# A change to a kernel

A Trainium2 kernel in raw Bass. Each change is traced through the code before it is run; then its result is given, and at the end why.

## The inputs

From the reference program:

~~~python
kernel_name = 'mk_seq_preln_d1_jaxref_r8_5cc6df'
_drawn_inputs = setup_inputs
def setup_inputs(seed: int=0):
    np.random.seed(seed)
    _w = jnp.asarray
    def _L0_attn_setup():
        import jax, jax.numpy as jnp
        import numpy as np
        HEADS = 16
        DIM_HEAD = 64
        ROT_DIM = 32
        SCALE = DIM_HEAD ** (-0.5)
        def _rope(x):
            n = x.shape[2]
            inv_freq = 1.0 / 10000.0 ** (jnp.arange(0, ROT_DIM, 2, dtype=jnp.float32) / ROT_DIM)
            ang = jnp.arange(n, dtype=jnp.float32)[:, None] * inv_freq[None, :]
            cos, sin = (jnp.cos(ang), jnp.sin(ang))
            x_rot, x_pass = (x[..., :ROT_DIM], x[..., ROT_DIM:])
            x1 = x_rot[..., 0::2]
            x2 = x_rot[..., 1::2]
            y1 = x1 * cos - x2 * sin
            y2 = x2 * cos + x1 * sin
            y = jnp.stack([y1, y2], axis=-1).reshape(x_rot.shape)
            return jnp.concatenate([y, x_pass], axis=-1)
        key = jax.random.key(seed)
        ks = jax.random.split(key, 5)
        b, n, d = (4, 256, 128)
        inner = HEADS * DIM_HEAD
        return {'queries': jax.random.normal(ks[0], (b, n, d), jnp.float32), 'Wq': jax.random.normal(ks[1], (d, inner), jnp.float32) * d ** (-0.5), 'Wkv': jax.random.normal(ks[2], (d, 2 * inner), jnp.float32) * d ** (-0.5), 'Wout': jax.random.normal(ks[3], (inner, d), jnp.float32) * inner ** (-0.5), 'bout': jnp.zeros((d,), jnp.float32)}
    _L0_attn_in = _L0_attn_setup()
    def _L0_ffn_setup():
        import jax, jax.numpy as jnp
        import numpy as np
        D_MODEL, D_FF, RANK = (128, 512, 32)
        B, S = (4, 512)
        key = jax.random.key(seed)
        ks = jax.random.split(key, 7)
        return {'x': jax.random.normal(ks[0], (B, S, D_MODEL), dtype=jnp.float32), 'U1': jax.random.normal(ks[1], (D_MODEL, RANK), dtype=jnp.float32) * 0.02, 'V1': jax.random.normal(ks[2], (RANK, D_FF), dtype=jnp.float32) * 0.02, 'b1': jnp.zeros((D_FF,), dtype=jnp.float32), 'U2': jax.random.normal(ks[3], (D_FF, RANK), dtype=jnp.float32) * 0.02, 'V2': jax.random.normal(ks[4], (RANK, D_MODEL), dtype=jnp.float32) * 0.02, 'b2': jnp.zeros((D_MODEL,), dtype=jnp.float32)}
    _L0_ffn_in = _L0_ffn_setup()
    _d = {'L0_attn_queries': _L0_attn_in['queries'], 'L0_attn_Wq': _L0_attn_in['Wq'], 'L0_attn_Wkv': _L0_attn_in['Wkv'], 'L0_attn_Wout': _L0_attn_in['Wout'], 'L0_attn_bout': _L0_attn_in['bout'], 'L0_ffn_U1': _L0_ffn_in['U1'], 'L0_ffn_V1': _L0_ffn_in['V1'], 'L0_ffn_b1': _L0_ffn_in['b1'], 'L0_ffn_U2': _L0_ffn_in['U2'], 'L0_ffn_V2': _L0_ffn_in['V2'], 'L0_ffn_b2': _L0_ffn_in['b2']}
    _x0 = _d['L0_attn_queries']
    _d['L0_attn_queries'] = jax.random.normal(jax.random.fold_in(jax.random.key(seed), 1), (4, 1024, 128), dtype=_x0.dtype)
    del _x0
    return _d
def setup_inputs(seed=0):
    import zlib
    import numpy as np
    out = dict(_drawn_inputs(seed))
    spreads = {'L0_attn_bout': (0.0, 0.1), 'L0_ffn_b1': (0.0, 0.8), 'L0_ffn_b2': (0.0, 0.336)}
    factors = {'L0_ffn_U1': 8.0, 'L0_ffn_V1': 8.0, 'L0_ffn_U2': 8.0, 'L0_ffn_V2': 8.0}
    for name, (base, spread) in spreads.items():
        noise = np.random.default_rng([zlib.crc32(name.encode()), seed]).standard_normal(out[name].shape)
        drawn = base * np.exp(spread * noise) if base else spread * noise
        out[name] = jnp.asarray(drawn.astype(out[name].dtype))
    for name, factor in factors.items():
        out[name] = (out[name] * factor).astype(out[name].dtype)
    return out
~~~

## The kernel

This version passes the check below. Parts that the changes do not touch are left out, as marked.

~~~python
from contextlib import ExitStack
import numpy as np
import concourse.bass as bass
from concourse import mybir
from concourse.alu_op_type import AluOpType as ALU
ACT = mybir.ActivationFunctionType
AX = mybir.AxisListType.X
F32, F16, BF16 = mybir.dt.float32, mybir.dt.float16, mybir.dt.bfloat16
B, N, D = 4, 1024, 128
HEADS, DH, ROT = 16, 64, 32
FF, RANK = 512, 32
P = 128
TILES = B * N // P
KT = N // P
GH = 4
GROUPS = B * HEADS // GH
GPB = HEADS // GH
QW = 256
SLOTS = GH * N // QW
VW = 2 * DH + 1
VP = VW + 1
WSCALE = 16.0
MSCALE = 4096.0
EXP_SCALE = DH ** -0.5 / (WSCALE * WSCALE)
EPS = 1e-5
UNITS = 16
HALF = 8
FOLDS = 4
# ... lines 29 to 39 stand in the diff
    out = []
    for k in range(SLOTS):
# ... lines 42 to 47 stand in the diff
                    out.append((k, s, kind, (chunk, half)))
            if (k, s) in MAX_AT and not (last and k == SLOTS - 1):
                out += [(k, s, "max", (MAX_AT.index((k, s)), half)) for half in range(2)]
    return out
# ... lines 52 to 55 left out
class Iteration:
    def __init__(self, i, first=False, last=False):
        self.i, self.first, self.last = i, first, last
# ... lines 59 to 62 left out
    def at(self, k, s):
# ... lines 64 to 67 left out
def build(nc, x_d, wq_d, wkv_d, wout_d, bout_d, u1_d, v1_d, b1_d, u2_d, v2_d, b2_d, rope_d, ident_d, out_d):
    with ExitStack() as ctx:
        def sb(name, shape, dt):
            return ctx.enter_context(nc.sbuf_tensor(name, shape, dt))
        def pb(name, shape, dt):
            return ctx.enter_context(nc.psum_tensor(name, shape, dt))
        def sem(name):
            return ctx.enter_context(nc.semaphore(name))
        X = sb("X", [P, TILES, D], F32)
        XT = sb("XT", [P, 2, B * N], F16)
        WQK = sb("WQK", [P, 2, 2, 3, HEADS * ROT], F16)
        WV = sb("WV", [P, 2, HEADS * DH], F16)
        WO = sb("WO", [P, HEADS * DH // P, D], F32)
        ROPE = sb("ROPE", [P, 2, N], F32)
        IDENT = sb("IDENT", [P, P], F32)
        IDENT16 = sb("IDENT16", [P, P], F16)
        BO = sb("BO", [P, D], F32)
        B2 = sb("B2", [P, D], F32)
# ... lines 86 to 94 stand in the diff
        KL1 = QK[:, :, 1, :]
        QHL = QK[:, :, 2, :]
        QHM = QK[:, :, 3, :]
        V = sb("V", [P, GH, KT * VP], F16)
        STAGE = sb("STAGE", [P, 4, 2, N], F16)
        KS, QS = STAGE[:, 0:2, :, :], STAGE[:, 2:4, :, :]
        VS = sb("VS", [P, GH, KT * VP], F16)
# ... lines 102 to 105 left out
        PR = sb("PR", [P, 4, 1024], F16)
# ... lines 107 to 110 left out
        OG = sb("OG", [P, 2, KT, P], F32)
        OT = sb("OT", [P, N], F32)
        MS = sb("MS", [P, 2, HALF // 2, N], F16)
        MN = sb("MN", [P, 2, KT], F16)
        ST = sb("ST", [P, TILES, 6], F32)
        MV = sb("MV", [P, TILES, 2], F32)
        VE = sb("VE", [P, TILES], F32)
# ... lines 118 to 129 stand in the diff
        xt_made, xt_hi, xt_lo = sem("xt_made"), sem("xt_hi"), sem("xt_lo")
        w_hi, w_lo, w_swap, set_up, bias_in = sem("w_hi"), sem("w_lo"), sem("w_swap"), sem("set_up"), sem("bias_in")
        tile_made = sem("tile_made")
        rot_read, rot_sum, rot_hi, rot_lo = sem("rot_read"), sem("rot_sum"), sem("rot_hi"), sem("rot_lo")
        pass_hi, pass_lo, v_hi, v_lo = sem("pass_hi"), sem("pass_lo"), sem("v_hi"), sem("v_lo")
        turned, added, max_row = sem("turned"), sem("added"), sem("max_row")
        handed = [sem(f"handed{h}") for h in range(GH)]
        v_handed = [sem(f"v_handed{h}") for h in range(GH)]
# ... lines 138 to 149 stand in the diff
        def freed(kind, args, it):
            if kind == "proj":
                w, c, t = args
                g = it.i + 1
                if t in ("rot", "swap"):
                    return rot_read, g * 8 + ("qk".index(w) * 2 + c) * 2 + (t == "swap") + 1
# ... lines 156 to 161 stand in the diff
            nth = (it.i * 2 - chunk) * 2 + half + 1
            return (turned if kind == "turn" else added), nth
        def before(it, n):
            if n >= 2:
                return it.tiles[n - 2][2:], it
# ... lines 167 to 172 stand in the diff
            if w == "v":
                for r in range(2):
                    rows = bass.ds(b * N + (2 * c + r) * P, P)
                    cols = bass.ds(gi * GH * DH, GH * DH)
                    for n, (xp, wp) in enumerate(((0, 0), (0, 1), (1, 0))):
                        mm = e.matmul(T[bank][:, r * 256:(r + 1) * 256], XT[:, xp, rows], WV[:, wp, cols],
                                      start=(n == 0), stop=(n == 2))
            else:
                rows, cols = bass.ds(b * N + c * 512, 512), bass.ds(gi * GH * ROT, GH * ROT)
                kind = ("rot", "swap", "pass").index(t)
                for n, (xp, wp) in enumerate(((0, 0), (0, 1), (1, 0))):
                    mm = e.matmul(T[bank][:, :], WQK[:, "qk".index(w), wp, kind, cols], XT[:, xp, rows],
                                  start=(n == 0), stop=(n == 2))
            mm.then_inc(tile_made, 1)
        def max_tile(e, head, side, half, bank):
            if half == 0:
                e.wait_ge(max_found, 2 * head + 2)
            for j in range(4):
                mm = e.matmul(T[bank][DH:DH + 1, j * P:(j + 1) * P], MN[:, side, half * 4 + j:half * 4 + j + 1],
                              IDENT16[:, :], start=True, stop=True)
            mm.then_inc(tile_made, 1)
        def turn_tile(e, chunk, half, bank):
            for j in range(4):
                mm = e.transpose(T[bank][:, j * P:(j + 1) * P], OG[:, chunk, half * 4 + j, :], IDENT[:, :])
            mm.then_inc(tile_made, 1)
        def out_tile(e, chunk, half, bank, pair):
            for j in range(4):
                q = half * 4 + j
# ... lines 201 to 206 stand in the diff
                e.wait_ge(*freed(kind0, args0, it0))
                bank = n % 2
                if kind == "proj":
# ... lines 210 to 215 stand in the diff
                    turn_tile(e, chunk, half, bank)
                else:
                    chunk, half = args
                    e.wait_ge(*freed("turn", (chunk, 1), it))
                    out_tile(e, chunk, half, bank, ((it.i - chunk) % GPB) * 2 + chunk)
        def pe_scores(e, it, k, s):
            n, h, quarter = it.slot(k), k // 4, k % 4
            if quarter == 0 and s == 0:
                e.wait_ge(max_row, (it.i * GH + h) * 2 + 2)
            wait(e, exped, 4 * n + s - 1)
            for kk in range(2):
                keys = slice((2 * s + kk) * P, (2 * s + kk + 1) * P)
                rows = slice(quarter * QW, (quarter + 1) * QW)
                e.matmul(S[s % 2][:, kk, :], KHH[:, h, keys], QHL[:, h, rows], start=True, stop=False)
                mm = e.matmul(S[s % 2][:, kk, :], KL1[0:DH + 1, h, keys], QHM[0:DH + 1, h, rows],
                              start=False, stop=True)
            mm.then_inc(scored, 1)
        def pe_values(e, n, k, s, fills):
            qt, half, h, bank = s % 2, s // 2, (k % SLOTS) // 4, k % 2
# ... lines 235 to 290 left out
        def act_rot(e, args, g):
            w, c, _ = args
            st, nth = (QS, KS)["qk".index(w)], "qk".index(w) * 2 + c
            e.wait_ge(rot_sum, g * 4 + nth + 1)
            if nth == 0:
                for h in range(GH):
                    wait(e, handed[h], HAND * g)
            e.activation(st[:, 0, 0, c * 512:(c + 1) * 512], YR[:, :], ACT.Copy).then_inc(rot_hi, 1)
        def act_max(e, head, place, half, made, bank):
# ... lines 300 to 305 stand in the diff
                if kind == "proj":
                    act_tile(e, kind, args, made, it.i + 1, bank)
                elif kind == "max":
# ... lines 309 to 314 stand in the diff
            for n, kind, args in it.back(k, s, 3):
                if kind == "proj" and args[2] == "swap":
                    act_rot(e, args, it.i + 1)
        def act_copy_out(e, n, k):
            e.wait_ge(pv_done, 2 * n + 2)
            wait(e, normed, n - 1)
            e.activation(OS[:, k % 2, :, :], O[k % 2][:, :, 0:VW], ACT.Copy).then_inc(o_copied, 1)
        def act_unit(e, u, half, place_u):
# ... lines 323 to 326 left out
            e.activation(MS[:, (place_u // HALF) % 2, q, c * 512:(c + 1) * 512], M[place_u % 2][:, :], ACT.Copy,
                         scale=-1.0 / MSCALE).then_inc(unit_copied, 1)
# ... lines 329 to 343 left out
        def dve_tile(e, kind, args, made, g, bank):
# ... lines 345 to 357 left out
            else:
                e.wait_ge(v_hi, g * 4 + c + 1)
                vs = VS[:, :, :].rearrange("p h (t v) -> p h t v", v=VP)
                for r in range(2):
                    src = T[bank][:, r * 256:(r + 1) * 256].rearrange("p (h d) -> p h d", d=DH)
                    tt = e.tensor_tensor(vs[:, :, 2 * c + r, DH:2 * DH], src, vs[:, :, 2 * c + r, 0:DH], ALU.subtract)
                tt.then_inc(v_lo, 1)
        def dve_tiles(e, it, k, s):
            for n, kind, args in it.back(k, s, 1):
# ... lines 367 to 378 stand in the diff
                e.wait_ge(unit_copied, (half + 1) * HALF)
            for level in ((0,), (1, 2), (3,))[part]:
                w = N // 2 >> level
                if level:
                    e.wait_ge(folded, half * FOLDS + level)
                e.tensor_tensor(ms[:, :, 0:w], ms[:, :, 0:w], ms[:, :, w:2 * w], ALU.min).then_inc(folded, 1)
            if part == 2:
# ... lines 386 to 388 left out
        def dve_rest(e, n, k, pair):
            buf = (2 * k + pair) % 4
            e.wait_ge(exped, 4 * n + 2 * pair + 2)
            e.tensor_tensor(PR[:, buf, :], PF[:, buf, :], PF[:, buf, :].bitcast(BF16)[:, 1:2048:2],
                            ALU.subtract).then_inc(rest_made, 1)
        def dve_slot(e, it, k):
# ... lines 395 to 400 stand in the diff
                    dve_rest(e, n, k, 0)
                for part in range(3):
                    place_u = 4 * k + s + LEAD - 2 - part
                    if place_u % HALF == HALF - 1 and not (it.last and place_u >= GH * UNITS):
                        place = place_u // HALF
                        dve_fold(e, it.i * (GH * UNITS // HALF) + place, place, part)
        def pool_sum(e, args, g):
            w, c, _ = args
            nth = g * 4 + "qk".index(w) * 2 + c
# ... lines 410 to 412 left out
        def pool_rot(e, args, g):
            w, c, _ = args
            st, nth = (QS, KS)["qk".index(w)], "qk".index(w) * 2 + c
            cols = slice(c * 512, (c + 1) * 512)
            e.wait_ge(rot_hi, g * 4 + nth + 1)
            e.tensor_tensor(st[:, 1, 0, cols], YR[:, :], st[:, 0, 0, cols], ALU.subtract).then_inc(rot_lo, 1)
        def pool_norm(e, n, k):
            h, side, q = (k % SLOTS) // 4, k % 2, (k % 4) * 2
            e.wait_ge(o_copied, n + 1)
            wait(e, normed, n)
            e.tensor_tensor(ON[:, :, :], OS[:, side, :, 0:DH], OS[:, side, :, DH:2 * DH], ALU.add).then_inc(o_sum, 1)
            e.tensor_tensor(RS[:, :, :], OS[:, side, :, 2 * DH:VW], MINUS_ONE[:, :, :], ALU.pow).then_inc(o_sum, 1)
# ... lines 425 to 430 stand in the diff
                    if kind == "proj" and args[2] == "swap":
                        pool_sum(e, args, it.i + 1)
                for n, kind, args in it.back(k, s, 4):
                    if kind == "proj" and args[2] == "swap":
                        pool_rot(e, args, it.i + 1)
                if s == 2 and (not it.first or k >= 2):
                    if k - 2 == 0 and not it.first:
                        e.wait_ge(*freed("turn", (0, 1), Iteration(it.i - 1)))
# ... lines 439 to 444 stand in the diff
                sp.dma_start(V[:, h, :], VS[:, h, :]).then_inc(v_handed[h], 16)
                return
            for t in range(2):
                top, low = slice(32 * t, 32 * t + 32), slice(DH + 32 * t, DH + 32 * t + 32)
                sp.dma_start(QK[top, h, 0:2, :], STAGE[rows, 0:2, t, :]).then_inc(handed[h], 16)
                sp.dma_start(QK[top, h, 2:4, :], STAGE[rows, 2:3, t, :].broadcast_to([32, 2, N])).then_inc(handed[h], 16)
                sp.dma_start(QK[low, h, 0:3:2, :], STAGE[rows, 0:4:3, t, :]).then_inc(handed[h], 16)
        def sp_iteration(sp, it):
            for what, h in HAND_ORDER:
# ... lines 454 to 462 left out
                else:
                    sp.wait_ge(scored, (it.i - (h == GH - 1)) * 64 + 16 * h + 16)
                hand_over(sp, what, h)
        block = ctx.enter_context(nc.Block())
        def loop(e, body):
            body(e, Iteration(0, first=True))
            with e.Fori(1, GROUPS - 1) as i:
                body(e, Iteration(i))
# ... lines 471 to 477 stand in the diff
        def _(sp):
            xr = x_d.rearrange("b (t p) d -> p (b t) d", p=P)
            sp.dma_start(X[:, 0:KT, :], xr[:, 0:KT, :]).then_inc(x_in[0], 16)
            sp.dma_start(IDENT[:, :], ident_d).then_inc(rope_in, 16)
            sp.dma_start(WRAW[:, 1:3, :], wkv_d.rearrange("p (a n) -> p a n", a=2)).then_inc(w_in, 16)
            sp.dma_start(ROPE[:, :, :], rope_d.rearrange("p (a n) -> p a n", a=2)).then_inc(rope_in, 16)
            for b in range(1, B):
                sp.dma_start(X[:, b * KT:(b + 1) * KT, :], xr[:, b * KT:(b + 1) * KT, :]).then_inc(x_in[b], 16)
# ... lines 486 to 492 left out
            for h in range(GH):
                hand_over(sp, "v", h)
            loop(sp, sp_iteration)
            for c in range(FC):
                sp.wait_ge(f_out, c + 1)
                sp.dma_start(out_d.rearrange("b (t p) d -> p (b t) d", p=P)[:, 4 * c:4 * c + 4, :],
                             X[:, 4 * c:4 * c + 4, :]).then_inc(stored, 16)
# ... lines 500 to 512 stand in the diff
            pool.memset(VS[:, :, :].rearrange("p h (t v) -> p h t v", v=VP)[:, :, :, 2 * DH:VP], WSCALE).then_inc(set_up, 1)
            pool.wait_ge(rope_in, 32)
            pool.tensor_copy(IDENT16[:, :], IDENT[:, :]).then_inc(set_up, 1)
            for w in range(2):
                pool.wait_ge(w_lo, 2 * w + 1)
                pair = WQK[:, w, :, 0, :].rearrange("p a (n e) -> p a n e", e=2)
                swap = WQK[:, w, :, 1, :].rearrange("p a (n e) -> p a n e", e=2)
                pool.tensor_scalar(swap[:, :, :, 0], pair[:, :, :, 1], -1.0, None, ALU.mult).then_inc(w_swap, 1)
                pool.tensor_copy(swap[:, :, :, 1], pair[:, :, :, 0]).then_inc(w_swap, 1)
            for args in PROJ:
                if args[2] == "pass":
# ... lines 524 to 531 stand in the diff
                    xs = X[:, b * KT + t, :]
                    tt = pool.tensor_tensor(xs, xs, BO[:, :], ALU.add)
                tt.then_inc(bias_in, 1)
            def body(e, it):
                for k in range(SLOTS):
                    pool_slot(e, it, k)
# ... lines 538 to 544 stand in the diff
            act.dma_start(BO[:, :], bout_d.rearrange("(a n) -> a n", a=1).broadcast_to([P, D])).then_inc(small_in, 16)
# ... lines 546 to 554 stand in the diff
                    for kind, d0 in ((0, 0), (2, ROT)):
                        act.activation(WQK[:, w, 0, kind, :].rearrange("p (h d) -> p h d", d=ROT),
                                       src[:, :, d0:d0 + ROT], ACT.Copy, scale=WSCALE).then_inc(w_hi, 1)
                else:
                    act.activation(WV[:, 0, :], WRAW[:, 2, :], ACT.Copy, scale=WSCALE).then_inc(w_hi, 1)
            def xt_part(c):
                act.wait_ge(xt_made, c + 1)
                act.activation(XT[:, 0, c * 512:(c + 1) * 512], S[c % 2][:, :, :].rearrange("p a b -> p (a b)"),
                               ACT.Copy).then_inc(xt_hi, 1)
# ... lines 564 to 583 left out
                    act_slot(e, it, k)
            loop(act, body)
            act_copy_out(act, END - 2, SLOTS - 2)
            act_copy_out(act, END - 1, SLOTS - 1)
# ... lines 588 to 603 stand in the diff
                pe.wait_ge(xn_made, c // 2 + 1)
                if c == 0:
                    pe.wait_ge(rope_in, 32)
                wait(pe, xt_lo, c - 1)
                for j in range(4):
                    mm = pe.transpose(S[c % 2][:, :, :].rearrange("p a b -> p (a b)")[:, j * P:(j + 1) * P],
                                      XN[:, c * 4 + j, :], IDENT[:, :])
                mm.then_inc(xt_made, 1)
            turn_x(0)
            turn_x(1)
            pe.wait_ge(xt_lo, 2)
            pe.wait_ge(w_swap, 4)
            pe.wait_ge(w_lo, 5)
            pre = Iteration(-1)
            for n, args in enumerate(PROJ):
                if n >= 2:
                    pe.wait_ge(*freed("proj", PROJ[n - 2], pre))
# ... lines 621 to 627 stand in the diff
            for u in range(LEAD):
                if u % UNITS == 0:
                    pe.wait_ge(handed[u // UNITS], HAND)
                wait(pe, unit_copied, u - 1)
                unit = u % UNITS
                pe.matmul(M[u % 2][:, :], QHL[:, u // UNITS, (unit // 2) * P:(unit // 2 + 1) * P],
                          KHH[:, u // UNITS, (unit % 2) * 512:(unit % 2 + 1) * 512],
# ... lines 635 to 639 left out
            pe.wait_ge(xt_lo, 8)
            def body(e, it):
                for k in range(SLOTS):
                    if k == 4 and it.first:
                        e.wait_ge(wo_in, 16)
                    pe_slot(e, it, k)
# ... lines 646 to 651 stand in the diff
                kind, args = lastit.tiles[half - 2][2:]
                pe.wait_ge(*freed(kind, args, lastit))
                turn_tile(pe, 1, half, half)
# ... lines 655 to 699 stand in the diff
                for t in range(t0, t1):
                    bs = dve.bn_stats(ST[:, t, :], X[:, t, :])
                bs.then_inc(s1, 1)
                dve.wait_ge(s1, base + 1)
                for t in range(t0, t1):
                    ba = dve.bn_aggr(MV[:, t, :], ST[:, t, :])
                ba.then_inc(s2, 1)
                dve.wait_ge(s2, base + 1)
                dve.tensor_scalar(VE[:, t0:t1], MV[:, t0:t1, 1], EPS, None, ALU.add).then_inc(var_eps, 1)
            def ln_apply(t0, t1, s):
                for t in range(t0, t1):
                    ts = dve.tensor_scalar(XN[:, t, :], X[:, t, :], MV[:, t, 0:1], RSTD[:, t:t + 1],
                                           ALU.subtract, ALU.mult)
                ts.then_inc(s, 1)
# ... lines 714 to 747 left out
            for half in range(2):
                for part in range(3):
                    dve_fold(dve, half, half, part)
            def body(e, it):
# ... lines 752 to 757 stand in the diff
            for half in range(2):
# ... lines 759 to 788 stand in the diff
    both = [np.tile(np.repeat(f(ang).T, 2, axis=0), (GH, 1)) for f in (np.cos, np.sin)]
    return np.ascontiguousarray(np.concatenate(both, axis=1).astype(np.float32))
ROPE_TABLE = rope_table()
IDENTITY = np.eye(P, dtype=np.float32)
_INS = ["L0_attn_queries", "L0_attn_Wq", "L0_attn_Wkv", "L0_attn_Wout", "L0_attn_bout", "L0_ffn_U1", "L0_ffn_V1",
        "L0_ffn_b1", "L0_ffn_U2", "L0_ffn_V2", "L0_ffn_b2"]
def kernel(**inputs):
# ... lines 796 to 800 left out
    args = [nc.dram_tensor(n, a.shape, mybir.dt.from_np(a.dtype), kind="ExternalInput").ap() for n, a in arrays.items()]
    args.append(nc.dram_tensor("out", (B, N, D), F32, kind="ExternalOutput").ap())
# ... lines 803 to 805 left out
~~~

## The check

Each version is built for the chip and then run in the instruction-level simulator with its race detector on. The run must end, and the outputs must be finite and agree with the reference within bounds. A version can fail by a data race, a semaphore race, a deadlock, NaN or inf, wrong values, a read of memory that it has not written, or a refusal by the build. The simulator fills memory that was never written with NaN and refuses most reads of bytes that still belong to an earlier tile.

## Change 1, to the kernel above

~~~diff
--- before.py
+++ after.py
@@ -29,11 +29,16 @@
 HAND = 6 * 16
 PV_LAG = 5
 LEAD = 24
+CHUNK = 4
+FC = TILES // CHUNK
+EARLY = (B - 1) * KT // CHUNK
 PROJ_AT = [(3, 3), (4, 0), (4, 1), (4, 3), (5, 0), (5, 1), (5, 3), (6, 0), (6, 1), (6, 3), (7, 0), (7, 3),
            (8, 0), (8, 1), (8, 3), (9, 0)]
 PROJ = [(w, c, t) for w in "qk" for c in range(2) for t in ("rot", "swap", "pass")] + [("v", c, "v") for c in range(4)]
 OUT_AT = {(4, 2): ("turn", 1, 0), (5, 2): ("turn", 1, 1), (6, 2): ("out", 1, 0), (8, 2): ("out", 1, 1),
           (12, 0): ("turn", 0, 0), (12, 2): ("turn", 0, 1), (13, 0): ("out", 0, 0), (13, 2): ("out", 0, 1)}
+TURN_X_AT = [(c + 2, 1) for c in range(EARLY)]
+DOWN_AT = [(c + 3, 0) for c in range(EARLY)]
 MAX_AT = [(3, 2), (7, 2), (11, 2), (15, 2)]
 HAND_ORDER = [("qk", 3), ("v", 3), ("qk", 0), ("qk", 1), ("v", 0), ("v", 1), ("qk", 2), ("v", 2)]
 def tiles_of(first, last):
@@ -42,6 +47,10 @@
         for s in range(4):
             if (k, s) in PROJ_AT and not last:
                 out.append((k, s, "proj", PROJ[PROJ_AT.index((k, s))]))
+            if last and (k, s) in TURN_X_AT:
+                out.append((k, s, "turn_x", TURN_X_AT.index((k, s))))
+            if last and (k, s) in DOWN_AT:
+                out.append((k, s, "down", DOWN_AT.index((k, s))))
             if (k, s) in OUT_AT:
                 kind, chunk, half = OUT_AT[k, s]
                 if not (first and chunk == 1):
@@ -86,9 +95,12 @@
         B1 = sb("B1", [P, FF // P], F32)
         B1R = sb("B1R", [FF // P, P], F32)
         U1 = sb("U1", [P, RANK], F32)
-        V1 = sb("V1", [RANK, FF], F32)
+        V1 = sb("V1", [3 * RANK, FF], F32)
         U2 = sb("U2", [P, FF // P, RANK], F32)
-        V2 = sb("V2", [RANK, D], F32)
+        V2 = sb("V2", [2 * RANK, D], F32)
+        U1P = sb("U1P", [P, 2, 3, RANK], F16)
+        V1P = sb("V1P", [3 * RANK, FF], F16)
+        U2P = sb("U2P", [P, FF // P, 2, RANK], F16)
         WRAW = sb("WRAW", [P, 3, HEADS * DH], F32)
         QK = sb("QK", [P, GH, 4, N], F16)
         KHH = QK[:, :, 0, :]
@@ -118,12 +130,16 @@
         MINUS_HALF = sb("MINUS_HALF", [P, TILES], F32)
         RSTD = sb("RSTD", [P, TILES], F32)
         XN = PF[:, :, :].rearrange("p a (t d) -> p (a t) d", d=D)
-        XT2, PT2, QT2, _ = (QK[:, h, :, :].rearrange("p a b -> p (a b)").bitcast(F32) for h in range(GH))
-        HG, HG2 = (STAGE[:, a:a + 2, :, :].rearrange("p a b c -> p (a b c)").bitcast(F32) for a in (0, 2))
+        XN2 = WRAW[:, :, :].rearrange("p a (t d) -> p (a t) d", d=D)
+        DOWN = STAGE[:, 0:2, :, :].rearrange("p a b c -> p (a b c)")
+        H = [QK[:, h, :, :].rearrange("p a b -> p (a b)").bitcast(F32) for h in range(2)]
+        HR = [QK[:, 2, 2 * a:2 * a + 2, :].rearrange("p a b -> p (a b)") for a in range(2)]
+        QT = QK[:, 3, :, :].rearrange("p a b -> p (a b)").bitcast(F32)
         S = [pb(f"S{n}", [P, 2, QW], F32) for n in range(2)]
         M = [pb(f"M{n}", [P, 512], F32) for n in range(2)]
         O = [pb(f"O{n}", [P, 2, 256], F32) for n in range(2)]
         T = [pb(f"TILE{n}", [P, 512], F32) for n in range(2)]
+        HB = [s[:, :, :].rearrange("p a b -> p (a b)") for s in S] + [m[:, :] for m in M]
         x_in = [sem(f"x_in{b}") for b in range(B)]
         w_in, wo_in, small_in, rope_in = sem("w_in"), sem("wo_in"), sem("small_in"), sem("rope_in")
         stats, aggr, var_eps, rstd, xn_made = (sem(n) for n in ("stats", "aggr", "var_eps", "rstd", "xn_made"))
@@ -138,12 +154,14 @@
         unit_made, unit_copied, folded, max_found = (sem(n) for n in ("unit_made", "unit_copied", "folded", "max_found"))
         scored, exped, rest_made = sem("scored"), sem("exped"), sem("rest_made")
         pv_done, o_copied, o_sum, normed = sem("pv_done"), sem("o_copied"), sem("o_sum"), sem("normed")
-        f_stats, f_aggr, f_xn = sem("f_stats"), sem("f_aggr"), sem("f_xn")
-        f_turn, f_xt, f_p, f_pc, f_h, f_g, f_q, f_qc, f_y, f_out = (
-            sem(f"f_{n}") for n in ("turn", "xt", "p", "pc", "h", "g", "q", "qc", "y", "out"))
-        f_bias, stored = sem("f_bias"), sem("stored")
+        f_w_hi, f_w_lo, f_stats, f_aggr, f_xn = (sem(f"f_{n}") for n in ("w_hi", "w_lo", "stats", "aggr", "xn"))
+        f_xt_hi, f_xt_lo, f_down_hi, f_down_lo = (sem(f"f_{n}") for n in ("xt_hi", "xt_lo", "down_hi", "down_lo"))
+        f_h, f_gelu, f_rest, f_q, f_qt, f_y, f_out, f_bias = (
+            sem(f"f_{n}") for n in ("h", "gelu", "rest", "q", "qt", "y", "out", "bias"))
+        stored = sem("stored")
         powers_set = sem("powers_set")
         b1_turned, b1_copied = sem("b1_turned"), sem("b1_copied")
+        SMALL = 10 * 16
         def wait(e, s, value):
             if not (isinstance(value, int) and value <= 0):
                 e.wait_ge(s, value)
@@ -156,6 +174,10 @@
                 if t == "pass":
                     return pass_lo, g * 4 + "qk".index(w) * 2 + c + 1
                 return v_lo, g * 4 + c + 1
+            if kind == "turn_x":
+                return f_xt_lo, args + 1
+            if kind == "down":
+                return f_down_lo, args + 1
             if kind == "max":
                 return max_row, (it.i * GH + 1 + args[0]) * 2 + args[1] + 1
             chunk, half = args
@@ -167,6 +189,8 @@
             if it.first:
                 return [("proj", PROJ[-2 + n]), ("max", (-1, n))][1], it
             return Iteration(it.i - 1).tiles[n - 2][2:], Iteration(it.i - 1)
+        def normalised(t):
+            return XN2[:, t, :] if t < EARLY * CHUNK else XN[:, t - EARLY * CHUNK, :]
         def proj_tile(e, args, g, bank):
             w, c, t = args
             gi, b = g % GPB, g // GPB
@@ -201,6 +225,20 @@
                 mm = e.matmul(T[bank][:, j * P:(j + 1) * P], OT[:, q * P:(q + 1) * P], WO[:, pair, :],
                               start=True, stop=True)
             mm.then_inc(tile_made, 1)
+        def turn_x_tile(e, c, bank):
+            e.wait_ge(f_xn, c + 1)
+            for j in range(CHUNK):
+                mm = e.transpose(T[bank][:, j * P:(j + 1) * P], normalised(CHUNK * c + j), IDENT[:, :])
+            mm.then_inc(tile_made, 1)
+        def down_tile(e, c, bank):
+            if c == 0:
+                e.wait_ge(f_w_lo, 5)
+            e.wait_ge(f_xt_lo, c + 1)
+            rows = slice(c * 512, (c + 1) * 512)
+            for n, (wp, xp) in enumerate(((0, 0), (1, 0), (0, 1))):
+                mm = e.matmul(T[bank][0:3 * RANK, :], U1P[:, wp, :, :].rearrange("p a r -> p (a r)"),
+                              XT[:, xp, rows], start=(n == 0), stop=(n == 2))
+            mm.then_inc(tile_made, 1)
         def pe_tiles(e, it, k, s):
             for n, kind, args in it.at(k, s):
                 (kind0, args0), it0 = before(it, n)
@@ -210,6 +248,10 @@
                     proj_tile(e, args, it.i + 1, bank)
                 elif kind == "max":
                     max_tile(e, it.i * GH + 1 + args[0], (1 + args[0]) % 2, args[1], bank)
+                elif kind == "turn_x":
+                    turn_x_tile(e, args, bank)
+                elif kind == "down":
+                    down_tile(e, args, bank)
                 elif kind == "turn":
                     chunk, half = args
                     e.wait_ge(normed, it.slot(8 if chunk == 0 else 0))
@@ -300,6 +342,16 @@
             e.wait_ge(tile_made, made)
             e.activation(QHM[DH:DH + 1, place, half * 512:(half + 1) * 512], T[bank][DH:DH + 1, :],
                          ACT.Copy).then_inc(max_row, 1)
+        def act_turn_x(e, c, made, bank):
+            e.wait_ge(tile_made, made)
+            e.activation(XT[:, 0, c * 512:(c + 1) * 512], T[bank][:, :], ACT.Copy).then_inc(f_xt_hi, 1)
+        def act_down(e, c, made, bank):
+            e.wait_ge(tile_made, made)
+            if c == 0:
+                for h in range(GH):
+                    e.wait_ge(handed[h], HAND * GROUPS)
+            e.activation(DOWN[0:3 * RANK, c * 512:(c + 1) * 512], T[bank][0:3 * RANK, :],
+                         ACT.Copy).then_inc(f_down_hi, 1)
         def act_tiles(e, it, k, s):
             for n, kind, args in it.at(k, s):
                 made, bank = it.tile0 + n + 1, n % 2
@@ -309,6 +361,10 @@
                     if args[1] == 0:
                         wait(e, scored, (it.i * GH + 1 + args[0]) * 16 - 48)
                     act_max(e, None, (1 + args[0]) % GH, args[1], made, bank)
+                elif kind == "turn_x":
+                    act_turn_x(e, args, made, bank)
+                elif kind == "down":
+                    act_down(e, args, made, bank)
                 elif kind == "turn":
                     e.wait_ge(tile_made, made)
                     e.activation(OT[:, args[1] * 512:(args[1] + 1) * 512], T[bank][:, :], ACT.Copy).then_inc(turned, 1)
@@ -367,12 +423,64 @@
                 made, bank = it.tile0 + n + 1, n % 2
                 if kind == "proj":
                     dve_tile(e, kind, args, made, it.i + 1, bank)
+                elif kind == "turn_x":
+                    dve_turn_x(e, args, bank)
+                elif kind == "down":
+                    dve_down(e, args, bank)
                 elif kind == "out":
                     chunk, half = args
                     b = (it.i - chunk) // GPB
                     e.wait_ge(tile_made, made)
                     xs = X[:, bass.ds(b * KT + half * 4, 4), :]
                     e.tensor_tensor(xs, T[bank][:, :].rearrange("p (t d) -> p t d", d=D), xs, ALU.add).then_inc(added, 1)
+        def dve_turn_x(e, c, bank):
+            cols = slice(c * 512, (c + 1) * 512)
+            e.wait_ge(f_xt_hi, c + 1)
+            e.tensor_tensor(XT[:, 1, cols], T[bank][:, :], XT[:, 0, cols], ALU.subtract).then_inc(f_xt_lo, 1)
+        def dve_down(e, c, bank):
+            mid = DOWN[RANK:2 * RANK, c * 512:(c + 1) * 512]
+            e.wait_ge(f_down_hi, c + 1)
+            e.tensor_tensor(mid, T[bank][RANK:2 * RANK, :], mid, ALU.subtract).then_inc(f_down_lo, 1)
+        def ff_stats(e, c):
+            for t in range(CHUNK * c, CHUNK * c + CHUNK):
+                bs = e.bn_stats(ST[:, t, :], X[:, t, :])
+            bs.then_inc(f_stats, 1)
+        def ff_aggr(e, c):
+            e.wait_ge(f_stats, c + 1)
+            for t in range(CHUNK * c, CHUNK * c + CHUNK):
+                ba = e.bn_aggr(MV[:, t, :], ST[:, t, :])
+            ba.then_inc(f_aggr, 1)
+            e.wait_ge(f_aggr, c + 1)
+            e.tensor_scalar(VE[:, CHUNK * c:CHUNK * c + CHUNK], MV[:, CHUNK * c:CHUNK * c + CHUNK, 1], EPS, None,
+                            ALU.add).then_inc(var_eps, 1)
+        def ff_apply(e, c):
+            e.wait_ge(rstd, B + c + 1)
+            for t in range(CHUNK * c, CHUNK * c + CHUNK):
+                ts = e.tensor_scalar(normalised(t), X[:, t, :], MV[:, t, 0:1], RSTD[:, t:t + 1],
+                                     ALU.subtract, ALU.mult)
+            ts.then_inc(f_xn, 1)
+        def dve_ff(e, k, s):
+            if s == 1 and k < EARLY:
+                ff_stats(e, k)
+            if s == 3 and k < EARLY:
+                ff_aggr(e, k)
+            if s == 3 and 1 <= k <= EARLY:
+                ff_apply(e, k - 1)
+        def split_ff_weights(e):
+            e.wait_ge(small_in, SMALL)
+            for r in range(3):
+                e.tensor_scalar(U1P[:, 0, r, :], U1[:, :], WSCALE, None, ALU.mult).then_inc(f_w_hi, 1)
+            e.tensor_scalar(V1P[:, :], V1[:, :], WSCALE, None, ALU.mult).then_inc(f_w_hi, 1)
+            e.tensor_scalar(U2P[:, :, 0, :], U2[:, :, :], WSCALE, None, ALU.mult).then_inc(f_w_hi, 1)
+            e.wait_ge(f_w_hi, 5)
+            for r in range(3):
+                e.scalar_tensor_tensor(U1P[:, 1, r, :], U1[:, :], WSCALE, U1P[:, 0, r, :], ALU.mult,
+                                       ALU.subtract).then_inc(f_w_lo, 1)
+            low = V1P[2 * RANK:3 * RANK, :]
+            e.scalar_tensor_tensor(low, V1[2 * RANK:3 * RANK, :], WSCALE, low, ALU.mult,
+                                   ALU.subtract).then_inc(f_w_lo, 1)
+            e.scalar_tensor_tensor(U2P[:, :, 1, :], U2[:, :, :], WSCALE, U2P[:, :, 0, :], ALU.mult,
+                                   ALU.subtract).then_inc(f_w_lo, 1)
         def dve_fold(e, half, place, part):
             ms = MS[:, place % 2, :, :]
             if part == 0:
@@ -395,6 +503,8 @@
             n = it.slot(k)
             for s in range(4):
                 dve_tiles(e, it, k, s)
+                if it.last:
+                    dve_ff(e, k, s)
                 if s == 0 and (not it.first or k > 0):
                     dve_rest(e, it.slot(k - 1), k - 1, 1)
                 if s == 2:
@@ -425,6 +535,13 @@
             e.wait_ge(o_sum, 2 * n + 2)
             e.tensor_tensor(OG[:, h // 2, q:q + 2, (h % 2) * DH:(h % 2 + 1) * DH], ON[:, :, :],
                             RS[:, :, :].broadcast_to([P, 2, DH]), ALU.mult).then_inc(normed, 1)
+        def take_rstd(pool, nth, t0, t1):
+            pool.wait_ge(var_eps, nth + 1)
+            pool.tensor_tensor(RSTD[:, t0:t1], VE[:, t0:t1], MINUS_HALF[:, t0:t1], ALU.pow).then_inc(rstd, 1)
+        def pool_ff_bias(e, c):
+            e.wait_ge(f_xn, c + 1)
+            xs = X[:, CHUNK * c:CHUNK * c + CHUNK, :]
+            e.tensor_tensor(xs, xs, B2[:, None, :].broadcast_to([P, CHUNK, D]), ALU.add).then_inc(f_bias, 1)
         def pool_slot(e, it, k):
             for s in range(4):
                 for n, kind, args in it.back(k, s, 1):
@@ -439,6 +556,10 @@
                     if k - 2 == 8 and not it.first:
                         e.wait_ge(*freed("turn", (1, 1), it))
                     pool_norm(e, it.slot(k - 2), k - 2)
+                if it.last and s == 0 and 1 <= k <= EARLY:
+                    take_rstd(e, B + k - 1, CHUNK * (k - 1), CHUNK * k)
+                if it.last and s == 0 and 2 <= k <= EARLY + 1:
+                    pool_ff_bias(e, k - 2)
         def hand_over(sp, what, h):
             rows = slice(32 * h, 32 * h + 32)
             if what == "v":
@@ -471,7 +592,6 @@
             body(e, Iteration(GROUPS - 1, last=True))
         END = GROUPS * SLOTS
         end = Iteration(GROUPS)
-        FC = B * N // 512
         tail0 = PRE_TILES + FIRST_TILES + (GROUPS - 2) * MID_TILES + len(tiles_of(False, True))
         assert tail0 % 2 == 0
         @block.sync
@@ -500,13 +620,10 @@
             sp.wait_ge(stored, 16 * FC)
         @block.gpsimd
         def _(pool):
-            def take_rstd(nth, t0, t1):
-                pool.wait_ge(var_eps, nth + 1)
-                pool.tensor_tensor(RSTD[:, t0:t1], VE[:, t0:t1], MINUS_HALF[:, t0:t1], ALU.pow).then_inc(rstd, 1)
             pool.memset(MINUS_HALF[:, :], -0.5).then_inc(powers_set, 1)
             pool.memset(MINUS_ONE[:, :, :], -1.0).then_inc(powers_set, 1)
             pool.wait_ge(powers_set, 2)
-            take_rstd(0, 0, KT)
+            take_rstd(pool, 0, 0, KT)
             pool.wait_ge(rstd, 1)
             pool.memset(QK[DH:DH + 32, :, 1, :], MSCALE).then_inc(set_up, 1)
             pool.wait_ge(set_up, 1)
@@ -524,8 +641,8 @@
                     pool_sum(pool, args, 0)
                     pool_rot(pool, args, 0)
             for b in range(1, B):
-                take_rstd(b, b * KT, (b + 1) * KT)
-            pool.wait_ge(small_in, 16 * 7)
+                take_rstd(pool, b, b * KT, (b + 1) * KT)
+            pool.wait_ge(small_in, SMALL)
             for b in range(B):
                 pool.wait_ge(xn_made, b + 1)
                 for t in range(KT):
@@ -538,7 +655,10 @@
             loop(pool, body)
             pool_norm(pool, END - 2, SLOTS - 2)
             pool_norm(pool, END - 1, SLOTS - 1)
-            take_rstd(B, 0, TILES)
+            for c in range(EARLY, FC):
+                take_rstd(pool, B + c, CHUNK * c, CHUNK * c + CHUNK)
+            for c in range(EARLY, FC):
+                pool_ff_bias(pool, c)
         @block.scalar
         def _(act):
             act.dma_start(WRAW[:, 0, :], wq_d).then_inc(w_in, 16)
@@ -546,9 +666,11 @@
             act.dma_start(B2[:, :], b2_d.rearrange("(a n) -> a n", a=1).broadcast_to([P, D])).then_inc(small_in, 16)
             act.dma_start(B1R[:, :], b1_d.rearrange("(c p) -> c p", p=P)).then_inc(small_in, 16)
             act.dma_start(U1[:, :], u1_d).then_inc(small_in, 16)
-            act.dma_start(V1[:, :], v1_d).then_inc(small_in, 16)
+            for r in range(3):
+                act.dma_start(V1[r * RANK:(r + 1) * RANK, :], v1_d).then_inc(small_in, 16)
             act.dma_start(U2[:, :, :], u2_d.rearrange("(c p) r -> p c r", p=P)).then_inc(small_in, 16)
-            act.dma_start(V2[:, :], v2_d).then_inc(small_in, 16)
+            for r in range(2):
+                act.dma_start(V2[r * RANK:(r + 1) * RANK, :], v2_d).then_inc(small_in, 16)
             def w_part(w):
                 if w < 2:
                     src = WRAW[:, w, :].rearrange("p (h d) -> p h d", d=DH)
@@ -588,16 +710,28 @@
             for half in range(2):
                 act.wait_ge(tile_made, tail0 + half + 1)
                 act.activation(OT[:, half * 512:(half + 1) * 512], T[half][:, :], ACT.Copy).then_inc(turned, 1)
+            def gelu(c):
+                wait(act, f_q, c - 1)
+                for f in range(FF // P):
+                    act.wait_ge(f_h, 4 * c + f + 1)
+                    act.activation(H[c % 2][:, f * 512:(f + 1) * 512], HB[f], ACT.Gelu_apprx_tanh,
+                                   bias=B1[:, f:f + 1], scale=1.0 / (WSCALE * WSCALE)).then_inc(f_gelu, 1)
+            def q_copy(c):
+                act.wait_ge(f_q, c + 1)
+                wait(act, f_y, c - 3)
+                act.activation(QT[0:2 * RANK, (c % 4) * 512:(c % 4 + 1) * 512],
+                               O[c % 2][0:2 * RANK, :, :].rearrange("p a b -> p (a b)"), ACT.Copy,
+                               scale=1.0 / WSCALE).then_inc(f_qt, 1)
+            gelu(0)
             for c in range(FC):
-                act.wait_ge(f_turn, c + 1)
-                act.activation(XT2[:, (c % 4) * 512:(c % 4 + 1) * 512], M[0][:, :], ACT.Copy).then_inc(f_xt, 1)
-                for f in range(4):
-                    act.wait_ge(f_h, 4 * c + f + 1)
-                    if f == 0:
-                        wait(act, f_q, c - 1)
-                    act.activation((HG, HG2)[c % 2][:, f * 512:(f + 1) * 512],
-                                   S[f % 2][:, :, :].rearrange("p a b -> p (a b)"), ACT.Gelu_apprx_tanh,
-                                   bias=B1[:, f:f + 1]).then_inc(f_g, 1)
+                if c + 1 < FC:
+                    gelu(c + 1)
+                q_copy(c)
+                for late in range(EARLY, FC):
+                    if c == 2:
+                        act_turn_x(act, late, tail0 + 4 + late - EARLY + 1, late % 2)
+                    if c == 3:
+                        act_down(act, late, tail0 + 6 + late - EARLY + 1, late % 2)
         @block.tensor
         def _(pe):
             def turn_x(c):
@@ -621,7 +755,7 @@
                 proj_tile(pe, args, 0, n % 2)
             for c in range(2, 8):
                 turn_x(c)
-            pe.wait_ge(small_in, 16 * 7)
+            pe.wait_ge(small_in, SMALL)
             pe.transpose(M[0][:, 0:FF // P], B1R[:, :], IDENT[0:FF // P, 0:FF // P]).then_inc(b1_turned, 1)
             pe.wait_ge(b1_copied, 1)
             pe.wait_ge(set_up, 3)
@@ -646,6 +780,42 @@
             loop(pe, body)
             for back in range(4 * SLOTS - PV_LAG, 4 * SLOTS):
                 pe_values(pe, END - SLOTS + back // 4, back // 4, back % 4, GROUPS - 1)
+            def up(c):
+                pe.wait_ge(f_down_lo, c + 1)
+                for f in range(FF // P):
+                    wait(pe, f_gelu, 4 * (c - 1) + f + 1)
+                    pe.matmul(HB[f], V1P[:, f * P:(f + 1) * P], DOWN[0:3 * RANK, c * 512:(c + 1) * 512],
+                              start=True, stop=True).then_inc(f_h, 1)
+            def down2(c):
+                wait(pe, f_qt, c - 1)
+                for part in range(2):
+                    for f in range(FF // P):
+                        if part == 0:
+                            pe.wait_ge(f_gelu, 4 * c + f + 1)
+                            h = H[c % 2][:, :].bitcast(BF16)[:, f * 1024 + 1:(f + 1) * 1024:2]
+                        else:
+                            pe.wait_ge(f_rest, 2 * c + f // 2 + 1)
+                            h = HR[c % 2][:, f * 512:(f + 1) * 512]
+                        mm = pe.matmul(O[c % 2][0:2 * RANK, :, :].rearrange("p a b -> p (a b)"),
+                                       U2P[:, f, :, :].rearrange("p a r -> p (a r)"), h,
+                                       start=(part == 0 and f == 0), stop=(part == 1 and f == FF // P - 1))
+                mm.then_inc(f_q, 1)
+            def up2(c):
+                pe.wait_ge(f_qt, c + 1)
+                if c < 2:
+                    pe.wait_ge(added, GROUPS * 4)
+                elif c < 4:
+                    pe.wait_ge(f_down_lo, EARLY + c - 2 + 1)
+                else:
+                    pe.wait_ge(f_out, c - 1)
+                for j in range(CHUNK):
+                    at = (c % 4) * 512 + j * P
+                    mm = pe.matmul(T[c % 2][:, j * P:(j + 1) * P], QT[0:2 * RANK, at:at + P], V2[:, :],
+                                   start=True, stop=True)
+                mm.then_inc(f_y, 1)
+            pe.wait_ge(unit_copied, 64 * UNITS)
+            pe.wait_ge(exped, 4 * END)
+            up(0)
             pe.wait_ge(normed, END)
             lastit = Iteration(GROUPS - 1, last=True)
             for half in range(2):
@@ -655,45 +825,20 @@
             pe.wait_ge(turned, GROUPS * 4)
             for half in range(2):
                 out_tile(pe, 1, half, half, HEADS // 2 - 1)
-            pe.wait_ge(unit_copied, 64 * UNITS)
-            pe.wait_ge(exped, 4 * END)
-            def part_a(c):
-                pe.wait_ge(f_xn, c + 1)
-                wait(pe, f_xt, c)
-                for j in range(4):
-                    mm = pe.transpose(M[0][:, j * P:(j + 1) * P], XN[:, (4 * c + j) % 32, :], IDENT[:, :])
-                mm.then_inc(f_turn, 1)
-                pe.wait_ge(f_xt, c + 1)
-                wait(pe, f_pc, c)
-                pe.matmul(M[1][0:RANK, :], U1[:, :], XT2[:, (c % 4) * 512:(c % 4 + 1) * 512],
-                          start=True, stop=True).then_inc(f_p, 1)
-            def part_b(c):
-                pe.wait_ge(f_pc, c + 1)
-                for f in range(4):
-                    wait(pe, f_g, 4 * c + f - 1)
-                    pe.matmul(S[f % 2][:, :, :].rearrange("p a b -> p (a b)"), V1[:, f * P:(f + 1) * P],
-                              PT2[0:RANK, (c % 4) * 512:(c % 4 + 1) * 512], start=True, stop=True).then_inc(f_h, 1)
-            def part_c(c):
-                wait(pe, f_qc, c)
-                for f in range(4):
-                    pe.wait_ge(f_g, 4 * c + f + 1)
-                    mm = pe.matmul(O[0][0:RANK, :, :].rearrange("p a b -> p (a b)"), U2[:, f, :],
-                                   (HG, HG2)[c % 2][:, f * 512:(f + 1) * 512], start=(f == 0), stop=(f == 3))
-                mm.then_inc(f_q, 1)
-                pe.wait_ge(f_qc, c + 1)
-                wait(pe, f_out, c - 1) if c >= 2 else pe.wait_ge(added, GROUPS * 4)
-                for j in range(4):
-                    mm = pe.matmul(T[c % 2][:, j * P:(j + 1) * P],
-                                   QT2[0:RANK, (c % 4) * 512 + j * P:(c % 4) * 512 + (j + 1) * P], V2[:, :],
-                                   start=True, stop=True)
-                mm.then_inc(f_y, 1)
-            pe.wait_ge(o_copied, END)
-            part_a(0)
             for c in range(FC):
-                part_b(c)
                 if c + 1 < FC:
-                    part_a(c + 1)
-                part_c(c)
+                    up(c + 1)
+                down2(c)
+                if c == 3:
+                    for late in range(EARLY, FC):
+                        down_tile(pe, late, late % 2)
+                if c >= 1:
+                    up2(c - 1)
+                if c == 2:
+                    for late in range(EARLY, FC):
+                        pe.wait_ge(f_out, late - EARLY + 1)
+                        turn_x_tile(pe, late, late % 2)
+            up2(FC - 1)
         @block.vector
         def _(dve):
             def ln_stats(t0, t1, s1, s2, base):
@@ -752,6 +897,7 @@
                 for k in range(SLOTS):
                     if it.first and k == 12:
                         e.wait_ge(bias_in, B)
+                        split_ff_weights(e)
                     dve_slot(e, it, k)
             loop(dve, body)
             dve_rest(dve, END - 1, SLOTS - 1, 1)
@@ -759,30 +905,39 @@
                 dve.wait_ge(tile_made, tail0 + 2 + half + 1)
                 xs = X[:, (B - 1) * KT + half * 4:(B - 1) * KT + half * 4 + 4, :]
                 dve.tensor_tensor(xs, T[half][:, :].rearrange("p (t d) -> p t d", d=D), xs, ALU.add).then_inc(added, 1)
+            def rest(c):
+                wait(dve, f_q, c - 1)
+                for half in range(2):
+                    cols = slice(half * 1024, half * 1024 + 1024)
+                    dve.wait_ge(f_gelu, 4 * c + 2 * half + 2)
+                    dve.tensor_tensor(HR[c % 2][:, cols], H[c % 2][:, cols],
+                                      H[c % 2][:, :].bitcast(BF16)[:, half * 2048 + 1:half * 2048 + 2048:2],
+                                      ALU.subtract).then_inc(f_rest, 1)
+            def result(c):
+                dve.wait_ge(f_bias, c + 1)
+                dve.wait_ge(f_y, c + 1)
+                xs = X[:, CHUNK * c:CHUNK * c + CHUNK, :]
+                dve.tensor_tensor(xs, T[c % 2][:, :].rearrange("p (t d) -> p t d", d=D), xs, ALU.add).then_inc(f_out, 1)
+            rest(0)
             dve.wait_ge(added, GROUPS * 4)
+            for c in range(EARLY, FC):
+                ff_stats(dve, c)
+            for c in range(EARLY, FC):
+                ff_aggr(dve, c)
+            rest(1)
             dve.wait_ge(pv_done, 2 * END)
-            ln_stats(0, TILES, f_stats, f_aggr, 0)
-            dve.wait_ge(rstd, B + 1)
-            for c in range(FC):
-                ln_apply(4 * c, 4 * c + 4, f_xn)
-            dve.wait_ge(f_xn, FC)
-            for t in range(TILES):
-                tt = dve.tensor_tensor(X[:, t, :], X[:, t, :], B2[:, :], ALU.add)
-            tt.then_inc(f_bias, 1)
-            dve.wait_ge(f_bias, 1)
-            def copy_p(c):
-                dve.wait_ge(f_p, c + 1)
-                dve.tensor_copy(PT2[0:RANK, (c % 4) * 512:(c % 4 + 1) * 512], M[1][0:RANK, :]).then_inc(f_pc, 1)
-            copy_p(0)
-            for c in range(FC):
-                if c + 1 < FC:
-                    copy_p(c + 1)
-                dve.wait_ge(f_q, c + 1)
-                dve.tensor_copy(QT2[0:RANK, (c % 4) * 512:(c % 4 + 1) * 512],
-                                O[0][0:RANK, :, :].rearrange("p a b -> p (a b)")).then_inc(f_qc, 1)
-                dve.wait_ge(f_y, c + 1)
-                xs = X[:, 4 * c:4 * c + 4, :]
-                dve.tensor_tensor(xs, T[c % 2][:, :].rearrange("p (t d) -> p t d", d=D), xs, ALU.add).then_inc(f_out, 1)
+            for c in range(EARLY, FC):
+                ff_apply(dve, c)
+            for c in range(2, FC):
+                rest(c)
+                result(c - 2)
+                for late in range(EARLY, FC):
+                    if c == 3:
+                        dve_turn_x(dve, late, late % 2)
+                    if c == 4:
+                        dve_down(dve, late, late % 2)
+            result(FC - 2)
+            result(FC - 1)
 def rope_table():
     inv = np.float32(1.0) / np.float32(10000.0) ** (np.arange(0, ROT, 2, dtype=np.float32) / np.float32(ROT))
     ang = np.arange(N, dtype=np.float32)[:, None] * inv[None, :]
~~~

### Trace

1. The diff in order:
   - Constants: `CHUNK=4`, `FC=8`, `EARLY=6`, and new tile kinds `turn_x` and `down` in the last iteration.
   - Buffers: `V1` with 96 rows, `V2` with 64, fp16 `U1P`, `V1P`, `U2P`. Views `XN2` on `WRAW`, `DOWN` on `STAGE`, `H`/`HR`/`QT` on `QK`, and `HB` on the S and M banks.
   - Semaphores: a new `f_*` set; `SMALL` = 160.
   - `freed`, the PE/ACT/DVE tile helpers, `ff_stats`/`ff_aggr`/`ff_apply`, `split_ff_weights`.
   - Pool: `take_rstd` and `pool_ff_bias` per chunk.
   - ACT tail: `gelu`, `q_copy`, late `act_turn_x` and `act_down`.
   - PE tail: `up`, `down2`, `up2`, late tiles on T.
   - DVE tail: `rest`, `result`, late `dve_turn_x` and `dve_down`.

2. Weight loads. The DMAs on `small_in` are BO, B2, B1R, U1, three V1, U2 and two V2, ten in all, so 160 = `SMALL`. `f_w_hi` counts 3+1+1 = 5 and `f_w_lo` counts 3+1+1 = 5, which match the two waits for 5. The inputs of the `V1P` low split all start at partition 64, so no pair starts in different quadrants.

3. Arithmetic of the split. `down_tile` yields three identical 32-row copies at scale 16. DVE turns rows 32–63 of `DOWN` into the remainder. `V1P` holds high, high, low, so `up` sums high·high + high·rest + low·high at scale 256, and `gelu` uses `1.0 / (WSCALE * WSCALE)`. `QT` carries 64 rows, copied out with scale 1/16, against two copies of `V2`. The numbers agree.

4. Do the overlays destroy live data? `XN2` has 3·8 = 24 tiles, exactly EARLY·CHUNK, over raw weights consumed at setup. `act_down` at c = 0 waits `handed[h] >= HAND * GROUPS`; each `hand_over` of q/k adds 2·3·16 = 96 = `HAND`, so STAGE has been read 16 times. `gelu` writes `QK` only after `f_h`, which PE raises after `exped >= 4 * END` and `unit_copied >= 64 * UNITS`. Matmuls complete in program order per the Trainium skill's TensorE page, so scores and units have finished reading. These views hold.

5. The early part in iteration 15, for c = 0: stats at (0,1), aggr at (0,3), Pool `rstd` 5 at slot 1, apply at (1,3), `turn_x` at (2,1), DVE remainder at (2,2), `down` at (3,0). Batches 0–2 received their last attention add at i = 12, chunk 1 ((12−1)//4 = 2), so X is final there. Max at (3,2) needs `f_down_lo` 1 and `f_xt_lo` 2 from DVE steps (3,1) and (3,2), which run `dve_tiles` first in their step. At slot 8 all six early chunks are done: `f_down_lo` = 6.

6. The removed wait `pe.wait_ge(o_copied, END)`: does `down2(0)` overwrite `O[0]` too soon? PE still passes `pe.wait_ge(normed, END)`, and each `pool_norm` waits `o_copied` n+1, which covers it.

7. H and HR double buffers. `gelu(c)` and `rest(c)` wait `f_q >= c - 1`, the end of `down2(c-2)`, which itself waited on `f_rest`. `down2(c)` waits `f_qt >= c - 1`, the copy out of `O[c % 2]` two trips back. `QT` has four places and `q_copy` waits `f_y >= c - 3`. `up` waits on the `f_gelu` that read its bank one trip earlier. All counts match.

8. T banks in the PE tail, by hand.
   - c=0: `up(1)`, `down2(0)`.
   - c=1: `up(2)`, `down2(1)`, `up2(0)`; `f_y`=1.
   - c=2: `up(3)`, `down2(2)`, `up2(1)`, `f_y`=2; then `turn_x` 6 and 7 after `f_out` 1 and 2.
   - c=3: `up(4)`, `down2(3)`, `down_tile` 6 and 7 after `f_xt_lo` 7 and 8, then `up2(2)`. That last call takes `pe.wait_ge(f_down_lo, EARLY + c - 2 + 1)`, a wait for 7.

9. Who raises `f_down_lo` to 7? Only `dve_down(dve, 6, 0)` in the DVE tail. The DVE loop by hand:
   - c=2: `rest(2)`, `result(0)` (`f_y` 1).
   - c=3: `rest(3)`, `result(1)` (`f_y` 2), then `dve_turn_x` 6 and 7, giving `f_xt_lo` 7, 8.
   - c=4: `rest(4)`, then `result(2)`, and only after that `dve_down`, under `if c == 4`.

10. Can `result(2)` pass before `up2(2)`? It does `dve.wait_ge(f_y, c + 1)`, a wait for 3. `f_y` rises once per `up2`, so 3 comes only from `up2(2)`. PE stands in `up2(2)` waiting for `f_down_lo` 7, which stands behind `result(2)` on DVE. Neither queue can step past its own wait, so the cycle is closed.

11. Could ACT break it? ACT at c=2 does the late `act_turn_x`, with tile counts tail0+5 and +6. At c=3 it runs `gelu(4)`, `q_copy(3)` and `act_down` with tail0+7 and +8. These raise `f_down_hi` to 8, but the increment of `f_down_lo` is DVE's alone. ACT then stops in `gelu(5)`, whose `f_h` needs `up(5)` at PE's c=4. Pool has only `f_bias` left to give, which neither stuck wait names.

12. Is the cycle really reached? Before it, `rest(3)` needs `f_gelu` 16 and `f_q` 2, `down2(3)` needs `f_rest` 8, and `rest(4)` needs `f_gelu` 20 from `up(4)`, issued before the stuck wait. All are met, so both engines arrive there on every schedule.

13. Weighing: the printed counts show no unordered access before the tail, and new space is about 1.9 KiB per partition (384 + 1024 + 512 bytes), with the total not formable from the visible lines. The cycle between `up2(2)` and `result(2)` is certain. The forecast is a deadlock in the feed-forward tail: PE held at `f_down_lo` 7, DVE at `f_y` 3.

Verdict before the run: it deadlocks (chance of passing: 3 in 100).

### Result

The version deadlocked.

~~~text
DeadlockException: Deadlock detected!
simulate(): machine quiescent with 28 timeline(s) still parked — deadlock:
  core 0 I-218: parked on SemWait { wait: SyncWait { sync_type: semaphore, id: 167, ant_name: Some("f_out"), wait_mode: sem_ge_imm, wait_value: Some(3), wait_reg: None }, receive_overhead_ns: 0 }
  core 0 I-2730: parked on SemWait { wait: SyncWait { sync_type: semaphore, id: 161, ant_name: Some("f_h"), wait_mode: sem_ge_imm, wait_value: Some(21), wait_reg: None }, receive_overhead_ns: 8 }
  core 0 I-7300: parked on SemWait { wait: SyncWait { sync_type: semaphore, id: 160, ant_name: Some("f_down_lo"), wait_mode: sem_ge_imm, wait_value: Some(7), wait_reg: None }, receive_overhead_ns: 29 }
[cut]
~~~

## Trying a fix

Steps 8 to 10 found it: `f_down_lo` 7 is PE in `up2(2)`. `f_h` 21 is ACT in `gelu(5)`; `f_out` 3 fits SP's third store. DVE's `f_y` line is likely cut. `dve_down` must precede `result(2)`; turning `c == 4` into `c == 3` does that.

~~~diff
--- before.py
+++ after.py
@@ -935,5 +935,5 @@
                     if c == 3:
                         dve_turn_x(dve, late, late % 2)
-                    if c == 4:
+                    if c == 3:
                         dve_down(dve, late, late % 2)
             result(FC - 2)
~~~

At c = 3 DVE now alternates `dve_turn_x` and `dve_down`. `down_tile` 6 needs only `f_xt_lo` 7, and `act_down` needs `gelu(4)` and `q_copy(3)`, fed by `up(4)` and `down2(3)`; none needs `rest(4)` or `result(2)`. T banks keep their waits, and later `f_out`, `f_rest` and `f_q` counts close. The risk is a numerical or memory fault in the tail that the deadlock hid. Chance of passing: 88 in 100.

The patched version passed the check.

The run confirms that the check ends without a deadlock and with values within bounds; the patched version was not run on a chip. The patch cures the fault: `dve_down` now stands ahead of `result(2)`, and the order of PE and ACT is untouched. It gives up running `rest(4)` ahead of the late `dve_down` calls on DVE; no part of the change is lost.

## Why change 1 failed

The deciding rule is queue order: the Trainium skill's PSUM page gives VectorE a strict FIFO queue and has matmuls start and complete in program order, so a wait that is placed in front of an increment on the same engine holds that increment back.

Before the change `part_c` reused a T bank after `f_out` of two chunks earlier, and DVE had no late tile to serve between its results, so no such cycle could form.

A chip would hang too: the Trainium skill's page on debugging hangs names an unsatisfiable set of semaphore waits as a cause.

The trace in hindsight. The forecast of the trace was right. Step 10 decided it, on the order found in steps 8 and 9. The result confirms step 11, with ACT held in `gelu(5)`, and step 12's claim that the cycle is reached.

Step 4's "raw weights consumed at setup" rests partly on left-out lines. The trace named no second fault, and the patched version, which passed, showed none in this check.

To carry over. When work is interleaved into loops on several engines, write out each engine's order per trip and check that the increment one engine waits for is not placed, on another engine, behind a wait for what the first engine, directly or through further engines, has still to produce after its own wait.
